# Attention softmax: exponentials evacuated from PSUM in one- and two-bank groups, with regrouped score banks, waits and probability layout

A Trainium2 kernel in raw Bass, reviewed for correctness before it was run.

## The reference

~~~python
import numpy as np
import jax
import jax.numpy as jnp
def _softmax(x, axis=-1):
    return jax.nn.softmax(x, axis=axis)
def _gelu(x):
    return jax.nn.gelu(x, approximate=True)
def _silu(x):
    return jax.nn.silu(x)
def _sigmoid(x):
    return jax.nn.sigmoid(x)
def _layernorm(x, axis=-1, eps=1e-05):
    m = jnp.mean(x, axis=axis, keepdims=True)
    v = jnp.var(x, axis=axis, keepdims=True)
    return (x - m) / jnp.sqrt(v + eps)
def _scatter_add(tgt, idx, src, axis=0):
    return tgt.at[idx].add(src)
def _segment_sum(src, seg, n):
    return jax.ops.segment_sum(src, seg, n)
kernel_name = 'mk_adaln_d1_jaxref_r8_61d2ea'
def setup_inputs(seed: int=0):
    np.random.seed(seed)
    _w = jnp.asarray
    def _L0_attn_setup():
        import jax, jax.numpy as jnp
        import numpy as np
        NUM_HEAD = 16
        D_Q = 64
        D_KV = 64
        ROPE_BASE = 10000.0
        def _cos_sin(seq_len, dim):
            pos = jnp.arange(seq_len, dtype=jnp.float32)[:, None]
            ids = jnp.arange(dim // 2, dtype=jnp.float32)
            theta = ROPE_BASE ** (-2.0 * ids) / (dim // 2)
            r = pos * theta[None, :]
            return (jnp.cos(r), jnp.sin(r))
        def _rope(x, cos, sin):
            b, s, d = x.shape
            xv = x.reshape(b, s, d // 2, 2)
            x0, x1 = (xv[..., 0], xv[..., 1])
            out = jnp.stack([x0 * cos - x1 * sin, x1 * cos + x0 * sin], axis=-1)
            return out.reshape(b, s, d)
        key = jax.random.key(seed)
        ks = jax.random.split(key, 10)
        d_model, d_q, d_kv = (128, D_Q, D_KV)
        b, s = (2, 256)
        w = lambda k, i, o: jax.random.normal(k, (i, o), dtype=jnp.float32) * 0.02
        return {'x': jax.random.normal(ks[0], (b, s, d_model), dtype=jnp.float32), 'Wd_q_w': w(ks[1], d_model, d_q), 'Wd_q_b': jnp.zeros((d_q,), jnp.float32), 'Wu_q_w': w(ks[2], d_q, d_model), 'Wu_q_b': jnp.zeros((d_model,), jnp.float32), 'Wq_r_w': w(ks[3], d_q, d_model), 'Wq_r_b': jnp.zeros((d_model,), jnp.float32), 'Wk_r_w': w(ks[4], d_model, d_model), 'Wk_r_b': jnp.zeros((d_model,), jnp.float32), 'Wd_kv_w': w(ks[5], d_model, d_kv), 'Wd_kv_b': jnp.zeros((d_kv,), jnp.float32), 'Wu_k_w': w(ks[6], d_kv, d_model), 'Wu_k_b': jnp.zeros((d_model,), jnp.float32), 'Wu_v_w': w(ks[7], d_kv, d_model), 'Wu_v_b': jnp.zeros((d_model,), jnp.float32), 'Wo_w': w(ks[8], d_model, d_model), 'Wo_b': jnp.zeros((d_model,), jnp.float32)}
    _L0_attn_in = _L0_attn_setup()
    def _L0_ffn_setup():
        import jax, jax.numpy as jnp
        import numpy as np
        B, L, H, E, FF, C = (4, 256, 128, 8, 512, 2)
        key = jax.random.key(seed)
        ks = jax.random.split(key, 6)
        s = 0.02
        return {'x': jax.random.normal(ks[0], (B, L, H), dtype=jnp.float32), 'Wg': jax.random.normal(ks[1], (H, E), dtype=jnp.float32) * s, 'W1': jax.random.normal(ks[2], (E, H, FF), dtype=jnp.float32) * s, 'b1': jnp.zeros((E, FF), dtype=jnp.float32), 'W2': jax.random.normal(ks[3], (E, FF, H), dtype=jnp.float32) * s, 'b2': jnp.zeros((E, H), dtype=jnp.float32)}
    _L0_ffn_in = _L0_ffn_setup()
    _L0_c = _w((lambda *s: np.random.randn(*s).astype(np.float32) * 0.05)(4, 128))
    _L0_wmod = _w((lambda *s: np.random.randn(*s).astype(np.float32) * 0.05)(128, 6 * 128) * 128 ** (-0.5))
    _d = {'L0_attn_x': _L0_attn_in['x'], 'L0_attn_Wd_q_w': _L0_attn_in['Wd_q_w'], 'L0_attn_Wd_q_b': _L0_attn_in['Wd_q_b'], 'L0_attn_Wu_q_w': _L0_attn_in['Wu_q_w'], 'L0_attn_Wu_q_b': _L0_attn_in['Wu_q_b'], 'L0_attn_Wq_r_w': _L0_attn_in['Wq_r_w'], 'L0_attn_Wq_r_b': _L0_attn_in['Wq_r_b'], 'L0_attn_Wk_r_w': _L0_attn_in['Wk_r_w'], 'L0_attn_Wk_r_b': _L0_attn_in['Wk_r_b'], 'L0_attn_Wd_kv_w': _L0_attn_in['Wd_kv_w'], 'L0_attn_Wd_kv_b': _L0_attn_in['Wd_kv_b'], 'L0_attn_Wu_k_w': _L0_attn_in['Wu_k_w'], 'L0_attn_Wu_k_b': _L0_attn_in['Wu_k_b'], 'L0_attn_Wu_v_w': _L0_attn_in['Wu_v_w'], 'L0_attn_Wu_v_b': _L0_attn_in['Wu_v_b'], 'L0_attn_Wo_w': _L0_attn_in['Wo_w'], 'L0_attn_Wo_b': _L0_attn_in['Wo_b'], 'L0_ffn_Wg': _L0_ffn_in['Wg'], 'L0_ffn_W1': _L0_ffn_in['W1'], 'L0_ffn_b1': _L0_ffn_in['b1'], 'L0_ffn_W2': _L0_ffn_in['W2'], 'L0_ffn_b2': _L0_ffn_in['b2'], 'L0_c': _L0_c, 'L0_wmod': _L0_wmod}
    _x0 = _d['L0_attn_x']
    _d['L0_attn_x'] = jax.random.normal(jax.random.fold_in(jax.random.key(seed), 1), (4, 512, 128), dtype=_x0.dtype)
    del _x0
    return _d
def reference(L0_attn_x, L0_attn_Wd_q_w, L0_attn_Wd_q_b, L0_attn_Wu_q_w, L0_attn_Wu_q_b, L0_attn_Wq_r_w, L0_attn_Wq_r_b, L0_attn_Wk_r_w, L0_attn_Wk_r_b, L0_attn_Wd_kv_w, L0_attn_Wd_kv_b, L0_attn_Wu_k_w, L0_attn_Wu_k_b, L0_attn_Wu_v_w, L0_attn_Wu_v_b, L0_attn_Wo_w, L0_attn_Wo_b, L0_ffn_Wg, L0_ffn_W1, L0_ffn_b1, L0_ffn_W2, L0_ffn_b2, L0_c, L0_wmod):
    def _L0_attn_ref(x, Wd_q_w, Wd_q_b, Wu_q_w, Wu_q_b, Wq_r_w, Wq_r_b, Wk_r_w, Wk_r_b, Wd_kv_w, Wd_kv_b, Wu_k_w, Wu_k_b, Wu_v_w, Wu_v_b, Wo_w, Wo_b):
        import jax, jax.numpy as jnp
        import numpy as np
        NUM_HEAD = 16
        D_Q = 64
        D_KV = 64
        ROPE_BASE = 10000.0
        def _cos_sin(seq_len, dim):
            pos = jnp.arange(seq_len, dtype=jnp.float32)[:, None]
            ids = jnp.arange(dim // 2, dtype=jnp.float32)
            theta = ROPE_BASE ** (-2.0 * ids) / (dim // 2)
            r = pos * theta[None, :]
            return (jnp.cos(r), jnp.sin(r))
        def _rope(x, cos, sin):
            b, s, d = x.shape
            xv = x.reshape(b, s, d // 2, 2)
            x0, x1 = (xv[..., 0], xv[..., 1])
            out = jnp.stack([x0 * cos - x1 * sin, x1 * cos + x0 * sin], axis=-1)
            return out.reshape(b, s, d)
        b, s, d_model = x.shape
        h = NUM_HEAD
        hd = d_model // h
        scale = jnp.sqrt(jnp.float32(h + D_KV + D_Q))
        def heads(t):
            return t.reshape(b, s, h, hd).transpose(0, 2, 1, 3)
        cos, sin = _cos_sin(s, d_model)
        ct_q = x @ Wd_q_w + Wd_q_b
        qt_c = heads(ct_q @ Wu_q_w + Wu_q_b)
        qt_r = heads(_rope(ct_q @ Wq_r_w + Wq_r_b, cos, sin))
        query = qt_c + qt_r
        ct_kv = x @ Wd_kv_w + Wd_kv_b
        kt_c = heads(ct_kv @ Wu_k_w + Wu_k_b)
        kt_r = heads(_rope(x @ Wk_r_w + Wk_r_b, cos, sin))
        key = kt_c + kt_r
        value = heads(ct_kv @ Wu_v_w + Wu_v_b)
        attn = jnp.einsum('bhqd,bhkd->bhqk', query, key) / scale
        attn = jax.nn.softmax(attn, axis=-1)
        out = jnp.einsum('bhqk,bhkd->bhqd', attn, value)
        out = out.transpose(0, 2, 1, 3).reshape(b, s, d_model)
        return out @ Wo_w + Wo_b
    def _L0_ffn_ref(x, Wg, W1, b1, W2, b2):
        import jax, jax.numpy as jnp
        import numpy as np
        B, L, H, E, FF, C = (4, 256, 128, 8, 512, 2)
        b, l, h = x.shape
        e = Wg.shape[1]
        n = b * l
        k = min(max(int(n * C / e), 1), n)
        xt = x.reshape(n, h)
        S = jax.nn.sigmoid(xt @ Wg).T
        G, I = jax.lax.top_k(S, k)
        ex = xt[I]
        hid = jax.nn.gelu(jnp.einsum('ekh,ehf->ekf', ex, W1) + b1[:, None, :], approximate=False)
        out = (jnp.einsum('ekf,efh->ekh', hid, W2) + b2[:, None, :]) * G[..., None]
        new_x = jnp.zeros_like(xt).at[I.reshape(-1)].add(out.reshape(-1, h))
        return new_x.reshape(b, l, h)
    x = L0_attn_x
    mod = (_silu(L0_c) @ L0_wmod).reshape(L0_c.shape[0], 6, 1, -1)
    sa, ca, ga, sb, cb, gb = (mod[:, 0], mod[:, 1], mod[:, 2], mod[:, 3], mod[:, 4], mod[:, 5])
    ga = (2 * (ga >= 0) - 1) * jnp.maximum(jnp.abs(ga), 0.25)
    gb = (2 * (gb >= 0) - 1) * jnp.maximum(jnp.abs(gb), 0.25)
    h = _layernorm(x, axis=-1) * (1 + ca) + sa
    x = x + ga * _L0_attn_ref(h, L0_attn_Wd_q_w, L0_attn_Wd_q_b, L0_attn_Wu_q_w, L0_attn_Wu_q_b, L0_attn_Wq_r_w, L0_attn_Wq_r_b, L0_attn_Wk_r_w, L0_attn_Wk_r_b, L0_attn_Wd_kv_w, L0_attn_Wd_kv_b, L0_attn_Wu_k_w, L0_attn_Wu_k_b, L0_attn_Wu_v_w, L0_attn_Wu_v_b, L0_attn_Wo_w, L0_attn_Wo_b)
    h = _layernorm(x, axis=-1) * (1 + cb) + sb
    x = x + gb * _L0_ffn_ref(h, L0_ffn_Wg, L0_ffn_W1, L0_ffn_b1, L0_ffn_W2, L0_ffn_b2)
    return x
_drawn_inputs = setup_inputs
def setup_inputs(seed=0):
    import zlib
    import numpy as np
    out = dict(_drawn_inputs(seed))
    spreads = {'L0_attn_Wd_q_b': (0.0, 0.8),
     'L0_attn_Wu_q_b': (0.0, 0.8),
     'L0_attn_Wq_r_b': (0.0, 0.8),
     'L0_attn_Wk_r_b': (0.0, 0.8),
     'L0_attn_Wd_kv_b': (0.0, 0.8),
     'L0_attn_Wu_k_b': (0.0, 0.8),
     'L0_attn_Wu_v_b': (0.0, 0.8),
     'L0_attn_Wo_b': (0.0, 0.314),
     'L0_ffn_b1': (0.0, 0.8),
     'L0_ffn_b2': (0.0, 0.404)}
    factors = {'L0_attn_Wd_q_w': 8.0,
     'L0_attn_Wu_q_w': 8.0,
     'L0_attn_Wq_r_w': 8.0,
     'L0_attn_Wk_r_w': 8.0,
     'L0_attn_Wd_kv_w': 8.0,
     'L0_attn_Wu_k_w': 8.0,
     'L0_attn_Wu_v_w': 8.0,
     'L0_attn_Wo_w': 8.0,
     'L0_ffn_Wg': 2.796,
     'L0_ffn_W1': 5.222,
     'L0_ffn_W2': 4.752}
    for name, (base, spread) in spreads.items():
        noise = np.random.default_rng([zlib.crc32(name.encode()), seed]).standard_normal(out[name].shape)
        drawn = base * np.exp(spread * noise) if base else spread * noise
        out[name] = jnp.asarray(drawn.astype(out[name].dtype))
    for name, factor in factors.items():
        out[name] = (out[name] * factor).astype(out[name].dtype)
    return out
~~~

## The kernel before

This version passed the check below.

Parts that the change does not touch are left out, as marked.

~~~python
import numpy as np
import concourse.bass as bass
from concourse import mybir
from contextlib import ExitStack
NB, L, D = 4, 512, 128
NT = NB * L
NH, HD = 16, 8
DC = 64
TC = L // 128
NS = NB * NH // 4
NE, FF, CAP = 8, 512, 2
TOP = NT * CAP // NE
FC = FF // 128
SC = TOP // 128
SCALE = 1.0 / 12.0
EPS = 1e-5
PART_Q = [0, 0, 0, 1, 1, 2]
PART_K = [1, 0, 2, 0, 1, 0]
PR = 8 * len(PART_Q)
HW = D + NE + D
ROUNDS = 15
EXACT = 10
EXP_BANKS = [(4, 5)[n] if n < 2 else (4, 5, 7)[(n + 1) % 3] for n in range(2 * 2 * TC)]
TURN_BANKS, LAST_TURN = (0, 2), 7
CHUNKS, SLOT_BANK = ((0, 2), (2, NE)), (2, 6)
M_GA, M_SB, M_CB, M_GB = range(4)
def build(nc, t, out):
    fp32, bf16, fp16, i32 = mybir.dt.float32, mybir.dt.bfloat16, mybir.dt.float16, mybir.dt.int32
    ACT = mybir.ActivationFunctionType
    ALU = mybir.AluOpType
    AX = mybir.AxisListType
    ds = bass.ds
    qs_dram = nc.dram_tensor("q_parts", [NB, len(PART_Q), 2, HD, 8, L], bf16, kind="Internal").ap()
    ks_dram = nc.dram_tensor("k_parts", [NB, len(PART_Q), 2, HD, 8, L], bf16, kind="Internal").ap()
    rows_dram = nc.dram_tensor("rows", [NT, HW], fp32, kind="Internal").ap()
    ctx = ExitStack()
    with ctx:
        def sb(name, shape, dt=fp32):
            return ctx.enter_context(nc.sbuf_tensor(name, shape, dt))
        def sem(name):
            return ctx.enter_context(nc.semaphore(name))
        X = sb("X", [128, NB * TC, D])
        cT = sb("cT", [D, NB])
        wmod = sb("wmod", [D, 6 * D])
        w_x = sb("w_x", [D, 3 * D])
        w_ct = sb("w_ct", [128, 5 * D])
        bcol = sb("bcol", [D, 7])
        bv_row = sb("bv_row", [128, D])
        bo_row = sb("bo_row", [128, D])
        cos_t = sb("cos_t", [D, L])
        sin_t = sb("sin_t", [D, L])
        wo = sb("wo", [D, D])
        wg = sb("wg", [D, NE])
        wg_wide = sb("wg_wide", [D, 15 + 128])
        ident = sb("ident", [128, 128])
        se = sb("se", [D, 4, NB])
        modcol = sb("modcol", [D, 4, NB])
        modrow = sb("modrow", [128, NB, 4 * D])
        wo_g = sb("wo_g", [D, NB, D])
        bo_g = sb("bo_g", [128, NB, D])
        stat = sb("stat", [128, NB * TC, 6])
        mv = sb("mv", [128, NB * TC, 2])
        var = sb("var", [128, NB * TC])
        rstd = sb("rstd", [128, NB * TC])
        mhalf = sb("mhalf", [128, NB * TC])
        Vall = sb("Vall", [128, NB, 4, TC, 32])
        QB, KB = (sb(n, [128, 4, 2, L], bf16) for n in ("QB", "KB"))
        mx = sb("mx", [128, 2, 16])
        mxn, mxr = (sb(n, [16, 128]) for n in ("mxn", "mxr"))
        mxp = sb("mxp", [16, 2, 3, 128], bf16)
        big = sb("big", [128, 2 * 4 * TC * L])
        PT = big[:, :].rearrange("p (u j c q) -> p u j c q", u=2, j=4, c=TC)
        VA = sb("VA", [128, 2, TC, 4, 32])
        osb = sb("osb", [128, L])
        rs = sb("rs", [128, 16])
        An = sb("An", [128, NB, TC, 4, 32])
        def carve():
            at = [0]
            def view(*shape, dt=fp32):
                n = int(np.prod(shape)) * (4 if dt in (fp32, i32) else 2) // 4
                v = big[:, at[0]:at[0] + n]
                at[0] += n
                assert at[0] <= 2 * 4 * TC * L
                v = v if dt == fp32 else v.bitcast(dt)
                names = "abcd"[:len(shape)]
                return v.rearrange(f"p ({' '.join(names)}) -> p {' '.join(names)}", **dict(zip(names, shape)))
            return view
        view = carve()
        xn = view(NB * TC, D)
        hT, ct = view(NB, L), view(NB, L)
        kcs, kss, kad, kf, kr = (view(L) for _ in range(5))
        qcs, qss, qad, qu, qf, qr = (view(L) for _ in range(6))
        kp, qp = view(2, 3, L, dt=bf16), view(2, 3, L, dt=bf16)
        def flat(buf, letters):
            axes = " ".join(letters)
            return buf[:].rearrange(f"p {axes} -> p ({axes})")
        x2 = X
        aT = flat(QB, "abt")[:, 0:4 * L].bitcast(fp32).rearrange("p (u t) -> p u t", t=L)
        xn2 = flat(KB, "abt")[:, 0:4 * L].bitcast(fp32).rearrange("p (u c d) -> p u c d", u=2, c=TC)
        h2T = sb("h2T", [D, 2, L])
        rw = sb("rw", [128, NB * TC, D + NE])
# ... lines 102 to 108 left out
        NSEG = 128 // NE
        NSEG_ACT = 13
# ... lines 111 to 131 left out
        ps = ctx.enter_context(nc.psum_tensor("ps", [128, 8, 512], fp32))
# ... lines 133 to 149 left out
        l_e = [sem(f"l_e{r}") for r in range(4)]
        s_mx, s_mxd, s_mt, s_mn, s_pp, s_parts = (
            sem(n) for n in ("s_mx", "s_mxd", "s_mt", "s_mn", "s_pp", "s_parts"))
        s_sc, s_ex, s_va, s_pv, s_oe, s_ot, s_rs, s_no = (
# ... lines 154 to 179 left out
        def _(sp):
# ... lines 181 to 199 left out
            def store_parts(b, u):
                for buf, dram, order, done, w in ((kp, ks_dram, PART_K, s_kl, w_k),
# ... lines 202 to 204 left out
                    for p in range(3):
                        at = [j for j in range(len(order)) if order[j] == p]
                        step = at[1] - at[0] if len(at) > 1 else 1
                        sp.dma_start(
                            places[:, at[0]:at[-1] + 1:step, :],
                            buf[:, u, p, :].unsqueeze(1).to_broadcast([128, len(at), L])).then_inc(w[u], 16)
            def load_group(q, r):
                for buf, part in ((KB, ks_dram), (QB, qs_dram)):
                    for half in range(2):
                        b = slice(q, q + 1) if isinstance(q, int) else ds(q, 1)
                        src = part[b, :, half, :, 2 * r:2 * r + 2, :]
                        rows = slice(64 * half, 64 * half + PR)
                        sp.dma_start(buf[rows, r], src.rearrange("o j d i t -> (o j) d (i t)")).then_inc(l_g[r], 16)
            def load_max(s, r):
                sp.wait_ge(s_parts, s + 1)
                for half in range(2):
                    for p in range(3):
                        at = 64 * half + PR + p
                        sp.dma_start(QB[at:at + 1, r].rearrange("p i q -> p (i q)"),
                                     mxp[8 * half:8 * half + 8, r % 2, p, :]).then_inc(l_e[r], 16)
            def step(q, r, more_group=True):
                s = q * 4 + r
                if more_group:
                    sp.wait_ge(s_sc, 16 * s)
                    load_group(q + (r + 3) // 4, (r + 3) % 4)
                load_max(s + 1, (r + 1) % 4)
# ... lines 231 to 283 left out
        def _(pool):
# ... lines 285 to 290 left out
            for b in range(NB):
                t4 = slice(b * TC, (b + 1) * TC)
                pool.wait_ge(s_ln, b + 1)
                nc.gpsimd.tensor_tensor(rstd[:, t4], var[:, t4], mhalf[:, t4], ALU.pow).then_inc(s_rstd, 1)
            nc.gpsimd.memset(KB[:], 1.0).then_inc(s_one, 1)
            nc.gpsimd.memset(VA[:], 0.0).then_inc(s_prep, 1)
            pool.wait_ge(s_prep, 1)
            nc.gpsimd.memset(VA[:, :, :, :, HD:HD + 1], 1.0).then_inc(s_prep, 1)
            nc.gpsimd.memset(ones[:], 1.0).then_inc(s_ones, 1)
            nc.gpsimd.memset(wg_wide[:], 0.0).then_inc(s_prep, 1)
# ... lines 301 to 304 left out
            def rotate_q(b):
                pool.wait_ge(s_qt, b + 2)
                nc.gpsimd.tensor_tensor(qad[:], qcs[:], qss[:], ALU.add).then_inc(s_qad, 1)
            def parts_q(b, u, more=True):
                pool.wait_ge(s_qad, b + 2)
                pool.wait_ge(s_u, b + 2)
# ... lines 311 to 333 left out
            def max_parts(s, u):
                if not (isinstance(s, int) and s < 2):
                    pool.wait_ge(s_sc, 16 * (s - 2) + 1)
                pool.wait_ge(s_mn, s + 1)
                pool.sem_inc(s_held, 1)
                nc.gpsimd.tensor_copy(mxp[:, u, 0, :], mxn[:]).then_inc(s_pp, 1)
# ... lines 340 to 367 left out
            def rows_2(b):
                pool.wait_ge(s_xn2, b + 1)
                rows = rw[:, b * TC:(b + 1) * TC, 0:D]
                scale, shift = (modrow[:, b:b + 1, m * D:(m + 1) * D].to_broadcast([128, TC, D]) for m in (M_CB, M_SB))
                nc.gpsimd.tensor_tensor(rows, xn2[:, b % 2], scale, ALU.mult).then_inc(s_xm2, 1)
                pool.wait_ge(s_xm2, b + 1)
                nc.gpsimd.tensor_tensor(rows, rows, shift, ALU.add).then_inc(s_h2, 1)
            rstd_2(0)
            rstd_2(1)
# ... lines 377 to 391 left out
            def scatter(e):
                if e > 0:
                    pool.wait_ge(w_sc[(e - 1) % 2], (e - 1) // 2 * 64 + 64)
                for c in range(SC):
                    if c % (SC // 2) == 0:
                        pool.wait_ge(s_yo, 2 * e + c // (SC // 2) + 1)
                    pool.indirect_dma_start(
                        out=out_rows, out_offset=bass.IndirectOffsetOnAxis(ap=idx[:, e, c:c + 1], axis=0),
                        in_=ys[:, e % 2, c, :], in_offset=None, compute_op=ALU.add).then_inc(w_sc[e % 2], 16)
            pool.wait_ge(w_gb, 16 * NB)
            pool.wait_ge(w_row, 16)
            pool.wait_ge(w_out, 16 * NB)
            for e in range(4):
                pool.wait_ge(s_idx, 4 if e < 2 else 8)
                gather(e)
            for e in range(NE):
                scatter(e)
                if e + 4 < NE - 1:
                    gather(e + 4)
                elif e + 4 == NE - 1:
                    gather(NE - 1, range(SC // 2))
                elif e + 4 == NE:
                    gather(NE - 1, range(SC // 2, SC))
            for u in range(2):
                pool.wait_ge(w_sc[u], 64 * (NE // 2))
        @block.scalar
        def _(act):
            act.wait_ge(l_c, 32)
            nc.scalar.activation(se[:, 0, :], cT[:], ACT.Exp, scale=-1.0).then_inc(s_silu, 1)
            def modrow_out(b):
                act.wait_ge(s_mod, b + 2)
# ... lines 423 to 426 left out
            def h_out(b):
                act.wait_ge(s_T, b + 1)
                nc.scalar.activation(hT[:, b, :], ps[:, 6 + b % 2, :], ACT.Identity,
                                     bias=modcol[:, 0, b:b + 1], scale=modcol[:, 1, b:b + 1]).then_inc(s_hT, 1)
            def ct_out(b):
                act.wait_ge(s_CT, b + 1)
# ... lines 433 to 447 left out
                    act.wait_ge(s_qc, b + 1)
                    act.wait_ge(s_qf, b + 1)
                    nc.scalar.activation(qu[:], ps[:, 4, :], ACT.Identity, bias=bcol[:, 1:2]).then_inc(s_u, 1)
                    act.wait_ge(s_kr, b + 1)
                    nc.scalar.activation(kp[:, u, 1, :], kr[:], ACT.Copy).then_inc(s_km, 1)
                    act.wait_ge(s_qf, b + 2)
                    act.wait_ge(w_q[u], it * 48 + 16)
                    nc.scalar.activation(qp[:, u, 0, :], qf[:], ACT.Copy).then_inc(s_qh, 1)
                    act.wait_ge(s_qr, b + 1)
                    nc.scalar.activation(qp[:, u, 1, :], qr[:], ACT.Copy).then_inc(s_qm, 1)
            def max_out(s):
                act.wait_ge(s_mt, s + 1)
                if not (isinstance(s, int) and s == 0):
                    act.wait_ge(s_parts, s)
                nc.scalar.activation(mxn[:], ps[0:16, 7, 0:128], ACT.Copy).then_inc(s_mn, 1)
            def out_copy(s):
                act.wait_ge(s_pv, s + 1)
                if not (isinstance(s, int) and s == 0):
                    act.wait_ge(s_ot, s)
                nc.scalar.activation(osb[:], ps[:, 6, :], ACT.Copy).then_inc(s_oe, 1)
            def gates_out(b):
                act.wait_ge(s_gl, b + 1)
                cols = slice(b * TC * NE, (b + 1) * TC * NE)
                nc.scalar.activation(ge[:, cols], ps[:, 1, cols], ACT.Exp, scale=-1.0).then_inc(s_ge, 1)
            def step(s, u, prev=True, more_max=True, last=False, banks=EXP_BANKS):
                for n in range(16):
                    if n == 0 and prev:
                        out_copy(s - 2)
                    if n == 2 and more_max:
                        max_out(s + 1)
                    if n == 9 and last:
                        out_copy(14)
                    if n in (7, 13) and last:
                        gates_out(n // 8)
                    i, kc, half = n // 8, (n // 2) % 4, n % 2
                    if n == 0 and not (isinstance(s, int) and s < 2):
                        act.wait_ge(s_pv, s - 1)
                    act.wait_ge(s_sc, 16 * s + n + 1)
                    nc.scalar.activation(PT[:, u, 2 * i + half, kc, :], ps[:, banks[n], :], ACT.Exp,
                                         scale=SCALE).then_inc(s_ex, 1)
            max_out(0)
            max_out(1)
            step(0, 0, prev=False, more_max=False)
            step(1, 1, prev=False)
            with act.Fori(1, NS // 2 - 1) as it:
                step(it * 2, 0)
                step(it * 2 + 1, 1)
            step(14, 0, banks=(4, 5) * 8)
            step(15, 1, more_max=False, last=True, banks=(4, 5) * 8)
            out_copy(15)
            gates_out(2)
            act.wait_ge(s_lg, 1)
            nc.scalar.activation(sv, ps[:, 3, 0:128], ACT.Exp, scale=-1.0).then_inc(s_sig, 1)
            gates_out(3)
            act.wait_ge(l_top, 16 * 8)
            nc.scalar.activation(tok32[:], tok16[:], ACT.Copy).then_inc(s_tok, 1)
            act.wait_ge(s_ones, 1)
            nc.scalar.activation(warm[:], ones[:, 0:1], ACT.Gelu)
            for n, (first, last) in enumerate(CHUNKS):
                if n == 1:
                    a_n = one_a[:, first * NSEG:last * NSEG, :].rearrange("p (e s) a -> p e s a", s=NSEG)
                    act.wait_ge(s_tok, 1)
                    act.wait_ge(s_one_a, 1)
                    for s in range(NSEG_ACT):
                        ins = nc.scalar.activation(a_n[:, :, s, :], a_n[:, :, s, :], ACT.Copy, scale=tok32[:, s:s + 1])
                    ins.then_inc(s_one_t, 1)
                act.wait_ge(s_slot, 3 * n + 1)
                cols = slice(first * 32, last * 32)
                nc.scalar.activation(slots[0:16, cols], ps[0:16, SLOT_BANK[n], cols], ACT.Copy).then_inc(s_slot, 1)
            act.wait_ge(l_top, 16 * 8)
            def gelu(e, u):
                if not (isinstance(e, int) and e < 2):
                    act.wait_ge(s_dn, (e - 1) * 2)
                for f in range(FC):
                    act.wait_ge(s_up, e * FC + f + 1)
                    bias = b1c[:, e, f:f + 1] if isinstance(e, int) else b1c[:, ds(e, 1), f]
                    nc.scalar.activation(hid[:, u, f, :], ps[:, 1 + f, :], ACT.Gelu, bias=bias).then_inc(s_gelu, 1)
            gelu(0, 0)
# ... lines 526 to 530 left out
        def _(dve):
# ... lines 532 to 556 left out
            dve.wait_ge(s_mod, 1)
            cols = ps[:, 4, 0:4 * NB].rearrange("p (j b) -> p j b", b=NB)
            nc.vector.tensor_copy(modcol[:, 0:4:2, :], cols[:, 0:4:2, :]).then_inc(s_modc, 1)
            nc.vector.tensor_scalar_add(modcol[:, 1:4:2, :], cols[:, 1:4:2, :], 1.0).then_inc(s_modc, 1)
            for b in range(1, NB):
                moments(b)
# ... lines 563 to 566 left out
            def gates_prep(n):
# ... lines 568 to 573 left out
                dve.wait_ge(s_gp, 4 * n + 2)
                nc.vector.scalar_tensor_tensor(out=mag_n, in0=mag_n, scalar=0.125, in1=sgn_n, op0=ALU.max,
                                               op1=ALU.mult).then_inc(s_gp, 1)
                nc.vector.tensor_scalar(cb[:, b2], cb[:, b2], 1.0, None, ALU.add)
                dve.wait_ge(s_gp, 4 * n + 3)
                nc.vector.tensor_scalar(v, mag_n, 4.0, None, ALU.mult).then_inc(s_gp, 1)
                dve.wait_ge(s_gp, 4 * n + 4)
                nc.vector.tensor_tensor(wo_g[:, b2], ga[:, b2], wo[:].unsqueeze(1).to_broadcast([D, 2, D]), ALU.mult)
# ... lines 582 to 595 left out
            def rotate_k(b):
# ... lines 597 to 599 left out
                nc.vector.scalar_tensor_tensor(out=kss[:], in0=ps[:, 3, :], scalar=bcol[:, 6:7], in1=sin_t[:],
                                               op0=ALU.add, op1=ALU.mult).then_inc(s_kt, 1)
            def parts_k(b, u, more=True):
                dve.wait_ge(s_kt, b + 2)
                nc.vector.tensor_tensor(kad[:], kcs[:], kss[:], ALU.add).then_inc(s_kad, 1)
# ... lines 605 to 624 left out
                nc.vector.tensor_tensor(kp[:, u, 2, :], kr[:], kp[:, u, 1, :], ALU.subtract).then_inc(s_kl, 1)
            def normed(s, bank):
                dve.wait_ge(s_ot, s + 1)
                o = ps[:, bank, :].rearrange("p (a d) -> p a d", d=32)
# ... lines 629 to 637 left out
            def maxima(s, u, n):
# ... lines 639 to 641 left out
                nc.vector.tensor_reduce(mx[:, u, :].rearrange("p (h a) -> p h a", h=2)[:, :, n],
                                        ps[:, max_bank(u, n):max_bank(u, n) + 2, :], AX.X, ALU.max,
                                        negate=True).then_inc(s_mxd, 1)
            def step(s, u, prev=True, more_max=True):
                for n in range(8):
                    if n == TC and prev:
# ... lines 648 to 650 left out
            def residual(b):
# ... lines 652 to 654 left out
                nc.vector.tensor_tensor(x2[:, rows], ps[:, 1, :].rearrange("p (c d) -> p c d", c=TC),
                                        X[:, rows, :], ALU.add).then_inc(s_x2, 1)
                dve.wait_ge(s_x2, b + 1)
                for n in t4:
# ... lines 659 to 664 left out
                dve.wait_ge(s_st2, b * 2 + 2)
                nc.vector.tensor_scalar_add(var2[:, rows], mv2[:, rows, 1], EPS).then_inc(s_v2, 1)
            def normed_2(b):
                dve.wait_ge(s_r2, b + 1)
# ... lines 669 to 687 left out
            def gates_in(b):
                cols = slice(b * TC * NE, (b + 1) * TC * NE)
                dve.wait_ge(s_ge, b + 1)
                nc.vector.tensor_scalar_add(ge[:, cols], ge[:, cols], 1.0).then_inc(s_g1, 1)
                dve.wait_ge(s_g1, b + 1)
                nc.vector.reciprocal(rw[:, b * TC:(b + 1) * TC, D:D + NE],
                                     ge[:, cols].rearrange("p (n e) -> p n e", e=NE)).then_inc(s_g, 1)
            rotate_k(0)
            with dve.Fori(0, NB // 2 - 1) as it:
# ... lines 697 to 760 left out
            for k in range(EXACT, ROUNDS):
# ... lines 762 to 765 left out
                reach(k)
                nc.vector.tensor_scalar(found, reached, scale_t[:, k:k + 1], None, ALU.mult).then_inc(s_found, 1)
                dve.wait_ge(s_found, k - EXACT + 1)
                nc.vector.scalar_tensor_tensor(
# ... lines 770 to 861 left out
        def _(pe):
            mm = nc.tensor.matmul
            pe.wait_ge(s_silu, 4)
            for j, m in enumerate((0, 1, 3, 4)):
                ins = mm(ps[:, 4, j * NB:(j + 1) * NB], wmod[:, m * D:(m + 1) * D], se[:, 3, :], start=True, stop=True)
            ins.then_inc(s_mod, 1)
            def modrows(b):
                if b >= 2:
                    pe.wait_ge(s_modr, b - 1)
                mm(ps[:, 2 + b % 2, :], se[:, 3, b:b + 1].to_broadcast([D, 128]), wmod[:, 2 * D:6 * D],
                   start=True, stop=True).then_inc(s_mod, 1)
            modrows(0)
            modrows(1)
            pe.wait_ge(l_id, 16)
            pe.wait_ge(s_modc, 2)
            for n in range(NB + 2):
# ... lines 878 to 886 left out
                if 1 <= n <= NB:
# ... lines 888 to 891 left out
                    if b >= 2:
                        pe.wait_ge(s_ct, b - 1)
                    mm(ps[:, b % 2, :], w_x[:, 0:D], hT[:, b, :], start=True, stop=True).then_inc(s_CT, 1)
                if n >= 2:
                    b = n - 2
# ... lines 897 to 899 left out
                    for c in range(TC):
                        ins = mm(ps[:, 4 + b % 2, c * 128:(c + 1) * 128], ct[64:128, b, c * 128:(c + 1) * 128],
                                 w_ct[64:128, 4 * D:5 * D], start=True, stop=True)
                    ins.then_inc(s_V, 1)
                if 2 <= n < NB:
                    modrows(n)
            pe.wait_ge(s_modr, NB)
            with pe.Fori(0, NB) as b:
                h_b = hT[:, ds(b, 1), :].rearrange("p o t -> p (o t)")
                c_b = ct[:, ds(b, 1), :].rearrange("p o t -> p (o t)")
                pe.wait_ge(s_kt, b + 1)
                mm(ps[:, 2, :], w_x[:, D:2 * D], h_b, start=True, stop=True)
                mm(ps[:, 3, :], w_x[:, 2 * D:3 * D], h_b, start=True, stop=True).then_inc(s_kAB, 1)
                pe.wait_ge(s_vd, NB)
                pe.wait_ge(s_kf, b + 1)
                mm(ps[:, 5, :], w_ct[:, 3 * D:4 * D], c_b, start=True, stop=True).then_inc(s_kc, 1)
                pe.wait_ge(s_qt, b + 1)
                mm(ps[:, 6, :], w_ct[:, D:2 * D], c_b, start=True, stop=True)
                mm(ps[:, 7, :], w_ct[:, 2 * D:3 * D], c_b, start=True, stop=True).then_inc(s_qAB, 1)
                pe.wait_ge(s_u, b + 1)
                mm(ps[:, 4, :], w_ct[:, 0:D], c_b, start=True, stop=True).then_inc(s_qc, 1)
            def max_unit(q, r, n):
                s, u = q * 4 + r, r % 2
                i, qc = n // 4, n % 4
                if n == 0:
                    pe.wait_ge(l_g[r], (q + 1) * 64)
                if n == TC + 1:
                    if not (isinstance(s, int) and s < 4):
                        pe.wait_ge(s_no, s - 3)
                elif not (isinstance(s, int) and 8 * s + n < 2):
                    pe.wait_ge(s_mxd, 8 * s + n - (n != TC))
                for half in range(2):
                    rows = slice(64 * half, 64 * half + PR)
                    ins = mm(ps[:, max_bank(u, n) + half, :], QB[rows, r, i, qc * 128:(qc + 1) * 128],
                             KB[rows, r, i, :], start=True, stop=True)
                ins.then_inc(s_mx, 1)
            def max_turn(s, u):
                pe.wait_ge(s_mxd, 8 * s + 8)
                if not (isinstance(s, int) and s == 0):
                    pe.wait_ge(s_mn, s)
                nc.tensor.transpose(ps[0:16, 7, 0:128], mx[:, u, :], ident[:]).then_inc(s_mt, 1)
            def exp_unit(q, r, n, banks=EXP_BANKS):
                s = q * 4 + r
                i, kc, half = n // 8, (n // 2) % 4, n % 2
                if n == 0:
                    pe.wait_ge(l_e[r], (q + 1) * 96)
                if banks is EXP_BANKS and n == 4:
                    pe.wait_ge(s_mn, s + 2)
                elif banks is EXP_BANKS and n > 4:
                    pe.wait_ge(s_ex, 16 * s + n - 2)
                elif not (isinstance(s, int) and 16 * s + n < 2):
                    pe.wait_ge(s_ex, 16 * s + n - 1)
                rows = slice(64 * half, 64 * half + PR + 3)
                mm(ps[:, banks[n], :], KB[rows, r, i, kc * 128:(kc + 1) * 128], QB[rows, r, i, :],
                   start=True, stop=True).then_inc(s_sc, 1)
            def weigh(s, u, kc, cols=slice(0, L)):
                if cols.start:
                    pass
                else:
                    pe.wait_ge(s_ex, 16 * s + 2 * kc + 10)
                if kc == 0 and not cols.start:
                    pe.wait_ge(s_va, s + 1)
                    if not (isinstance(s, int) and s == 0):
                        pe.wait_ge(s_oe, s)
                for j in range(4):
                    ins = mm(ps[32 * j:32 * j + 32, 6, cols], VA[:, u, kc, j, :], PT[:, u, j, kc, cols],
                             start=kc == 0 and not cols.start, stop=kc == TC - 1 and cols.stop == L)
                if kc == TC - 1 and cols.stop == L:
                    ins.then_inc(s_pv, 1)
            def out_turn(s, bank):
                pe.wait_ge(s_oe, s + 1)
                if bank == LAST_TURN:
                    pe.wait_ge(s_mn, NS)
                    pe.wait_ge(s_no, s)
                else:
                    pe.wait_ge(s_mxd, 8 * s + 8 * 4 + TC - 1)
                for c in range(TC):
                    ins = nc.tensor.transpose(ps[:, bank, c * 128:(c + 1) * 128], osb[:, c * 128:(c + 1) * 128], ident[:])
                ins.then_inc(s_ot, 1)
            def turn_a(b):
                pe.wait_ge(s_no, 4 * b + 4)
                if b >= 1:
                    pe.wait_ge(s_aTe, b)
                for c in range(TC):
                    ins = nc.tensor.transpose(ps[:, 0, c * 128:(c + 1) * 128],
                                              An[:, b, c].rearrange("p g d -> p (g d)"), ident[:])
                ins.then_inc(s_aT, 1)
            def project(b):
                pe.wait_ge(s_aTe, b + 1)
                if b >= 1:
# ... lines 990 to 992 left out
                for c in range(TC):
                    ins = mm(ps[:, 1, c * 128:(c + 1) * 128], aT[:, b % 2, c * 128:(c + 1) * 128],
                             wo_g[:, b, :], start=True, stop=True)
                ins.then_inc(s_y, 1)
            def turn_h(b):
# ... lines 998 to 1003 left out
            def route_top(b):
                pe.wait_ge(s_h2e, b + 1)
                for c in range(TC):
                    n = b * TC + c
                    ins = mm(ps[:, 3, 0:128], wg_wide[:, 15 - n:143 - n], h2T[:, b % 2, c * 128:(c + 1) * 128],
                             start=n == 0, stop=n == NB * TC - 1)
                if b == NB - 1:
                    ins.then_inc(s_lg, 1)
            def route_gates(b):
                pe.wait_ge(s_x2, max(b, NB - 2) + 1)
                if b >= 1:
                    pe.wait_ge(s_ge, b)
                for c in range(TC):
                    n = b * TC + c
                    ins = mm(ps[:, 1, n * NE:(n + 1) * NE], h2T[:, b % 2, c * 128:(c + 1) * 128], wg[:],
                             start=True, stop=True)
                ins.then_inc(s_gl, 1)
            def keep_warm(n):
                for _ in range(n):
                    mm(ps[:, 4, :], ident[:], wmod[:, 0:512], start=True, stop=True)
            def beside_14(n):
                for at, stage, b in ((0, turn_a, 0), (1, project, 0), (2, turn_a, 1), (4, project, 1),
                                     (5, turn_a, 2), (7, project, 2)):
                    if n == at:
                        stage(b)
            warm_x = ones[:].bitcast(bf16)
            def stay_warm(n):
                for _ in range(n):
                    mm(ps[:, 6, 0:256], warm_x[:, 0:128], warm_x, start=True, stop=True)
            def step(q, r, prev=True, prev2=True, more_max=True, turn=True, beside=None, banks=EXP_BANKS):
                s, u = q * 4 + r, r % 2
                for n in range(8):
                    if n == 1 and turn:
                        max_turn(s + 1, 1 - u)
                    if n == 4 and prev2:
                        out_turn(s - 2, TURN_BANKS[u] if more_max else LAST_TURN)
                    if more_max:
                        max_unit(q + (r + 2) // 4, (r + 2) % 4, n)
                    exp_unit(q, r, 2 * n, banks)
                    exp_unit(q, r, 2 * n + 1, banks)
                    if prev:
                        weigh(s - 1, 1 - u, n // 2, slice(n % 2 * (L // 2), (n % 2 + 1) * (L // 2)))
                    if beside is not None:
                        beside(n)
            pe.wait_ge(s_kt, NB + 1)
            for n in range(8):
                max_unit(0, 0, n)
            for done in (s_kf, s_u, s_qt):
                pe.wait_ge(done, NB + 1)
            max_turn(0, 0)
            pe.wait_ge(s_ones, 1)
            for n in range(8):
                max_unit(0, 1, n)
                stay_warm(4)
            max_turn(1, 1)
            step(0, 0, prev=False, prev2=False, turn=False, beside=lambda n: stay_warm(4))
            step(0, 1, prev2=False)
            step(0, 2)
            step(0, 3)
            with pe.Fori(1, NB - 1) as q:
                for r in range(4):
                    step(q, r)
            step(3, 0)
            step(3, 1)
            pe.wait_ge(s_mxd, 8 * NS)
            pe.wait_ge(s_gate, 2)
            pe.wait_ge(s_prep, 4)
            step(3, 2, more_max=False, beside=beside_14, banks=(4, 5) * 8)
            for n in range(8):
                if n == 4:
                    out_turn(13, LAST_TURN)
                exp_unit(3, 3, 2 * n, (4, 5) * 8)
                exp_unit(3, 3, 2 * n + 1, (4, 5) * 8)
                if n < TC:
                    weigh(14, 0, n)
                elif n > TC:
                    weigh(15, 1, n - TC - 1)
                if n in (0, 3, 7):
                    turn_h(n // 3)
                elif n in (2, 5):
                    route_top(n // 3)
                    route_gates(n // 3)
                elif n == 6:
                    out_turn(14, LAST_TURN)
            weigh(15, 1, TC - 1)
            route_top(2)
            out_turn(15, LAST_TURN)
            route_gates(2)
            turn_a(3)
            project(3)
            keep_warm(1)
            turn_h(3)
            route_top(3)
            route_gates(3)
            pe.wait_ge(l_top, 16 * 8)
            with pe.Fori(0, ROUNDS // 5) as it:
                for v in range(5):
                    pe.wait_ge(s_cnt, it * 5 + v + 1)
                    mm(ps[:, 0, 0:3], same_e[:], cnt3, start=True, stop=True).then_inc(s_tot, 1)
            pe.wait_ge(s_sel, 1)
            mm(ps[:, 0, 0:1], same_e[:], cnt_gt, start=True, stop=True)
            mm(ps[:, 0, 1:2], lower[:], ep[:, 127:128], start=True, stop=True).then_inc(s_selp, 1)
            pe.wait_ge(s_sel, 2)
            mm(ps[:, 0, 2:3], lower[:], pp[:, 127:128], start=True, stop=True).then_inc(s_selp, 1)
            pe.wait_ge(s_sel, 3)
            pe.wait_ge(s_ge, NB)
            nc.tensor.transpose(ps[:, 1, 0:128], junk, ident[:]).then_inc(s_selp, 1)
            def turn(e, u):
                pe.wait_ge(g_in[u], (e // 2 + 1) * 64)
                if not (isinstance(e, int) and e == 0):
                    pe.wait_ge(s_gx, e)
                for c in range(SC):
                    ins = nc.tensor.transpose(ps[:, 0, c * 128:(c + 1) * 128], ex[:, u, c, 0:D], ident[:])
                ins.then_inc(s_gt, 1)
            def up(e, u, chunks):
# ... lines 1119 to 1121 left out
                for f in chunks:
                    if not (isinstance(e, int) and e == 0):
                        pe.wait_ge(s_gelu, (e - 1) * FC + f + 1)
                    mm(ps[:, 1 + f, :], w1s[:, u, f * 128:(f + 1) * 128], exT[:, u, :],
                       start=True, stop=True).then_inc(s_up, 1)
            TURN_AT = 5
            for n, (first, last) in enumerate(CHUNKS):
                if n == 1:
                    keep_warm(4)
                pe.wait_ge(s_one_ab, n + 1)
                if n == 1:
                    pe.wait_ge(s_one_t, 1)
                for e in range(first, last):
                    if n == 1 and e == TURN_AT:
                        turn(0, 0)
                    for s in range(NSEG):
                        ins = mm(ps[0:16, SLOT_BANK[n], 32 * e:32 * e + 32], one_a[:, e * NSEG + s, :],
                                 one_b[:, e * NSEG + s, :], start=s == 0, stop=s == NSEG - 1)
                ins.then_inc(s_slot, 1)
                pe.wait_ge(s_slot, 3 * n + 2)
                for e in range(first, last):
                    ins = nc.tensor.transpose(ps[0:32, SLOT_BANK[n] + 1, 16 * e:16 * e + 16],
                                              slots[0:16, 32 * e:32 * e + 32], ident[0:16, 0:16])
                ins.then_inc(s_slot, 1)
            def down(e, u):
                pe.wait_ge(s_gelu, e * FC + FC)
                pe.wait_ge(l_w2[u], (e // 2 + 1) * 16)
                for c in range(SC):
                    h, at = c // (SC // 2), c % (SC // 2)
                    if at == 0 and not (isinstance(e, int) and e == 0):
                        pe.wait_ge(s_yb, e * 2 + h - 1)
                    for f in range(FC):
                        ins = mm(ps[:, 5 + h, at * 128:(at + 1) * 128], hid[:, u, f, c * 128:(c + 1) * 128],
                                 w2s[:, u, f, :], start=f == 0, stop=f == FC - 1)
                    if at == SC // 2 - 1:
# ... lines 1157 to 1180 left out
def kernel(**inputs):
# ... lines 1182 to 1192 left out
    arrays = {
# ... lines 1194 to 1211 left out
        "scale_t": np.tile(2.0 ** (2 * np.arange(ROUNDS - 1, -1, -1)), (128, 1)).astype(np.float32),
        "cand_t": np.tile(np.append(np.array([1, 2, 3, 0]) * 4 ** np.arange(ROUNDS - 1, -1, -1)[:, None], [[0] * 4], 0),
                          (128, 1, 1)).astype(np.int32),
        "iota32": np.tile(np.arange(32), (128, 1)).astype(np.float16),
# ... lines 1216 to 1219 left out
    t = {k: nc.dram_tensor("in_" + k, list(v.shape), mybir.dt.from_np(v.dtype), kind="ExternalInput").ap()
         for k, v in arrays.items()}
    out = nc.dram_tensor("out", [NB, L, D], mybir.dt.float32, kind="ExternalOutput").ap()
# ... lines 1223 to 1226 left out
~~~

## The change

The change cuts the number of ScalarE `Exp` instructions in an attention step that uses `EXP_GROUPS` from sixteen to ten by letting one `Exp` cover two adjacent PSUM banks. Score tiles of a width-two group go to banks 4 and 5, and single tiles go to bank 7, which they share with the transposed row maxima. `PT` is laid out in score order so that a group's output is contiguous. `s_ex` counts tiles rather than instructions, so the waits of the weighting matmuls stay as they are, and the maxima turn and its evacuation move later in the step.

~~~diff
--- before.py
+++ after.py
@@ -19,9 +19,11 @@
 PR = 8 * len(PART_Q)
 HW = D + NE + D
 ROUNDS = 15
 EXACT = 10
-EXP_BANKS = [(4, 5)[n] if n < 2 else (4, 5, 7)[(n + 1) % 3] for n in range(2 * 2 * TC)]
+EXP_GROUPS = ((0, 2), (2, 1), (3, 2), (5, 2), (7, 1), (8, 2), (10, 1), (11, 2), (13, 1), (14, 2))
+EXP_SINGLE = tuple((n, 1) for n in range(2 * 2 * TC))
+MAX_OUT_AT = 5
 TURN_BANKS, LAST_TURN = (0, 2), 7
 CHUNKS, SLOT_BANK = ((0, 2), (2, NE)), (2, 6)
 M_GA, M_SB, M_CB, M_GB = range(4)
 def build(nc, t, out):
@@ -68,9 +70,9 @@
         mx = sb("mx", [128, 2, 16])
         mxn, mxr = (sb(n, [16, 128]) for n in ("mxn", "mxr"))
         mxp = sb("mxp", [16, 2, 3, 128], bf16)
         big = sb("big", [128, 2 * 4 * TC * L])
-        PT = big[:, :].rearrange("p (u j c q) -> p u j c q", u=2, j=4, c=TC)
+        PT = big[:, :].rearrange("p (u n q) -> p u n q", u=2, n=4 * TC)
         VA = sb("VA", [128, 2, TC, 4, 32])
         osb = sb("osb", [128, L])
         rs = sb("rs", [128, 16])
         An = sb("An", [128, NB, TC, 4, 32])
@@ -468,33 +470,33 @@
             def gates_out(b):
                 act.wait_ge(s_gl, b + 1)
                 cols = slice(b * TC * NE, (b + 1) * TC * NE)
                 nc.scalar.activation(ge[:, cols], ps[:, 1, cols], ACT.Exp, scale=-1.0).then_inc(s_ge, 1)
-            def step(s, u, prev=True, more_max=True, last=False, banks=EXP_BANKS):
-                for n in range(16):
+            def step(s, u, prev=True, more_max=True, last=False, groups=EXP_GROUPS):
+                for n, width in groups:
                     if n == 0 and prev:
                         out_copy(s - 2)
-                    if n == 2 and more_max:
+                    if n == MAX_OUT_AT and more_max:
                         max_out(s + 1)
                     if n == 9 and last:
                         out_copy(14)
                     if n in (7, 13) and last:
                         gates_out(n // 8)
-                    i, kc, half = n // 8, (n // 2) % 4, n % 2
                     if n == 0 and not (isinstance(s, int) and s < 2):
                         act.wait_ge(s_pv, s - 1)
-                    act.wait_ge(s_sc, 16 * s + n + 1)
-                    nc.scalar.activation(PT[:, u, 2 * i + half, kc, :], ps[:, banks[n], :], ACT.Exp,
-                                         scale=SCALE).then_inc(s_ex, 1)
+                    act.wait_ge(s_sc, 16 * s + n + width)
+                    bank = 4 + n % 2 if groups is EXP_SINGLE else 4 if width == 2 else 7
+                    nc.scalar.activation(PT[:, u, n:n + width, :], ps[:, bank:bank + width, :], ACT.Exp,
+                                         scale=SCALE).then_inc(s_ex, width)
             max_out(0)
             max_out(1)
             step(0, 0, prev=False, more_max=False)
             step(1, 1, prev=False)
             with act.Fori(1, NS // 2 - 1) as it:
                 step(it * 2, 0)
                 step(it * 2 + 1, 1)
-            step(14, 0, banks=(4, 5) * 8)
-            step(15, 1, more_max=False, last=True, banks=(4, 5) * 8)
+            step(14, 0, groups=EXP_SINGLE)
+            step(15, 1, more_max=False, last=True, groups=EXP_SINGLE)
             out_copy(15)
             gates_out(2)
             act.wait_ge(s_lg, 1)
             nc.scalar.activation(sv, ps[:, 3, 0:128], ACT.Exp, scale=-1.0).then_inc(s_sig, 1)
@@ -936,22 +938,35 @@
             def max_turn(s, u):
                 pe.wait_ge(s_mxd, 8 * s + 8)
                 if not (isinstance(s, int) and s == 0):
                     pe.wait_ge(s_mn, s)
+                if not (isinstance(s, int) and (s < 2 or s == NS - 1)):
+                    pe.wait_ge(s_ex, 16 * (s - 1) + 3)
                 nc.tensor.transpose(ps[0:16, 7, 0:128], mx[:, u, :], ident[:]).then_inc(s_mt, 1)
-            def exp_unit(q, r, n, banks=EXP_BANKS):
+            def exp_unit(q, r, n, groups=EXP_GROUPS):
                 s = q * 4 + r
                 i, kc, half = n // 8, (n // 2) % 4, n % 2
                 if n == 0:
                     pe.wait_ge(l_e[r], (q + 1) * 96)
-                if banks is EXP_BANKS and n == 4:
-                    pe.wait_ge(s_mn, s + 2)
-                elif banks is EXP_BANKS and n > 4:
-                    pe.wait_ge(s_ex, 16 * s + n - 2)
-                elif not (isinstance(s, int) and 16 * s + n < 2):
+                first = isinstance(s, int) and s == 0
+                if groups is EXP_SINGLE:
+                    bank = 4 + n % 2
                     pe.wait_ge(s_ex, 16 * s + n - 1)
+                else:
+                    at = next(g for g, (m, w) in enumerate(groups) if m <= n < m + w)
+                    m, width = groups[at]
+                    bank = 7 if width == 1 else 4 + n - m
+                    if n == 7:
+                        pe.wait_ge(s_mn, s + 2)
+                    elif n == m and at >= 2:
+                        k = max(g for g in range(at) if groups[g][1] == width)
+                        pe.wait_ge(s_ex, 16 * s + sum(groups[k]))
+                    elif n == 0 and not first:
+                        pe.wait_ge(s_ex, 16 * s)
+                    elif n == 2 and not first:
+                        pe.wait_ge(s_ex, 16 * s - 2)
                 rows = slice(64 * half, 64 * half + PR + 3)
-                mm(ps[:, banks[n], :], KB[rows, r, i, kc * 128:(kc + 1) * 128], QB[rows, r, i, :],
+                mm(ps[:, bank, :], KB[rows, r, i, kc * 128:(kc + 1) * 128], QB[rows, r, i, :],
                    start=True, stop=True).then_inc(s_sc, 1)
             def weigh(s, u, kc, cols=slice(0, L)):
                 if cols.start:
                     pass
@@ -961,9 +976,9 @@
                     pe.wait_ge(s_va, s + 1)
                     if not (isinstance(s, int) and s == 0):
                         pe.wait_ge(s_oe, s)
                 for j in range(4):
-                    ins = mm(ps[32 * j:32 * j + 32, 6, cols], VA[:, u, kc, j, :], PT[:, u, j, kc, cols],
+                    ins = mm(ps[32 * j:32 * j + 32, 6, cols], VA[:, u, kc, j, :], PT[:, u, 2 * TC * (j // 2) + 2 * kc + j % 2, cols],
                              start=kc == 0 and not cols.start, stop=kc == TC - 1 and cols.stop == L)
                 if kc == TC - 1 and cols.stop == L:
                     ins.then_inc(s_pv, 1)
             def out_turn(s, bank):
@@ -1029,19 +1044,19 @@
             warm_x = ones[:].bitcast(bf16)
             def stay_warm(n):
                 for _ in range(n):
                     mm(ps[:, 6, 0:256], warm_x[:, 0:128], warm_x, start=True, stop=True)
-            def step(q, r, prev=True, prev2=True, more_max=True, turn=True, beside=None, banks=EXP_BANKS):
+            def step(q, r, prev=True, prev2=True, more_max=True, turn=True, beside=None, groups=EXP_GROUPS):
                 s, u = q * 4 + r, r % 2
                 for n in range(8):
-                    if n == 1 and turn:
+                    if n == 2 and turn:
                         max_turn(s + 1, 1 - u)
                     if n == 4 and prev2:
                         out_turn(s - 2, TURN_BANKS[u] if more_max else LAST_TURN)
                     if more_max:
                         max_unit(q + (r + 2) // 4, (r + 2) % 4, n)
-                    exp_unit(q, r, 2 * n, banks)
-                    exp_unit(q, r, 2 * n + 1, banks)
+                    exp_unit(q, r, 2 * n, groups)
+                    exp_unit(q, r, 2 * n + 1, groups)
                     if prev:
                         weigh(s - 1, 1 - u, n // 2, slice(n % 2 * (L // 2), (n % 2 + 1) * (L // 2)))
                     if beside is not None:
                         beside(n)
@@ -1067,14 +1082,14 @@
             step(3, 1)
             pe.wait_ge(s_mxd, 8 * NS)
             pe.wait_ge(s_gate, 2)
             pe.wait_ge(s_prep, 4)
-            step(3, 2, more_max=False, beside=beside_14, banks=(4, 5) * 8)
+            step(3, 2, more_max=False, beside=beside_14, groups=EXP_SINGLE)
             for n in range(8):
                 if n == 4:
                     out_turn(13, LAST_TURN)
-                exp_unit(3, 3, 2 * n, (4, 5) * 8)
-                exp_unit(3, 3, 2 * n + 1, (4, 5) * 8)
+                exp_unit(3, 3, 2 * n, EXP_SINGLE)
+                exp_unit(3, 3, 2 * n + 1, EXP_SINGLE)
                 if n < TC:
                     weigh(14, 0, n)
                 elif n > TC:
                     weigh(15, 1, n - TC - 1)
~~~

## The check

The check is the build for the chip, then a run in the instruction-level simulator with its race detector on. The run must end, and the outputs must be finite and agree with the reference within bounds. The ways it can end:

A. it passes
B. a data race: two accesses to the same memory (SBUF, PSUM or DRAM) that nothing orders, a PSUM bank conflict among them
C. a semaphore race: a wait that different increments can meet, or an increment or clear that is not ordered with a wait and can change what the wait sees
D. deadlock or hang: instructions wait on each other for ever, whether the build finds the cycle, the simulator stops, or the run times out
E. NaN or inf turns up in an output or on the way
F. wrong values: finite, but they differ from the reference by more than the check allows
G. a read of memory that was never written or still holds another tile's data, or an access out of bounds
H. the build refuses the kernel: no space, an operand or instruction that the hardware rules do not allow, or a check of the builder such as low-precision accumulation
I. the chip stops the program with an error

## The review, before the run

**Group table and layout.** The widths of `EXP_GROUPS` sum to 16. Both engines derive the same banks: pairs use 4 and 5, singles use 7. `PT[:, u, n]` has n = 8i + 2kc + half, and `weigh` reads `2 * TC * (j // 2) + 2 * kc + j % 2`, which is the same number for j = 2i + half. Safe.

**`PT` ordering.** `weigh` waits for 16s+10, +12, +14 and +16. After groups starting at 8, 10, 11, 13 and 14, `s_ex` stands at 10, 11, 13, 14 and 16, so every wait covers the tiles read. Reuse of `PT[:, u]` is held by `s_pv >= s - 1`. Safe.

**Two-bank read.** The Trainium skill's advanced details page allows one instruction to read several PSUM banks. The operand is [128, 2, 512], and DVE already reduces two banks at once. The increment of 2 on a compute semaphore is unusual, and the skill's main page says compute semaphores step by 1, so a small build risk remains.

**Banks 4 and 5.**
- Tile 0 waits for `16 * s`, so the last pair of the previous step is done.
- Tiles 3, 5, 8, 11 and 14 wait for +2, +5, +7, +10 and +13, each the end of the previous pair.
- The second tile of a pair follows on the same queue.
- On the change to `EXP_SINGLE` at s = 14, the wait for 223 is met only by 222→224, when the last pair ends.

Safe.

**Bank 7 in steps s ≥ 1.**
- Tile 2 waits for `16 * s - 2`, the end of the previous step's tile 13. ScalarE runs `max_out(s)` before that, so its read is covered too.
- `max_turn(s + 1)` waits for 16s+3, the end of tile 2's exponential.
- Tile 7 waits for `s_mn >= s + 2`.
- Tiles 10 and 13 wait for +8 and +11.
- For the turn of 15, which skips the new wait, tile 3 of step 14 has already waited for `s_ex` 226, past tile 13 of step 13.

Safe.

**Bank 7 in step 0, the least trusted place.** TensorE runs `max_turn(1, 1)`, which writes `ps[0:16, 7, 0:128]`, then enters `step(0, 0, ..., turn=False)`. ScalarE reads that region in `max_out(1)`, after `s_mt >= 2` and `s_parts >= 1`.

Tile 2 now goes to bank 7, but its wait stands under `elif n == 2 and not first`, and `first` is true at s = 0. Between the turn and tile 2, TensorE waits for these only:
- `l_g[2] >= 64`, a group load.
- `s_mxd >= 15` and then 16, both already met before the turn.
- `l_e[0] >= 96`, the loads of step 0's maxima, which follow `s_parts >= 1`.

`max_out(1)` itself starts after `s_parts >= 1`, so that signal cannot prove it has finished. None of the waits implies `s_mn >= 2`.

The old table put the first bank-7 tile at n = 4, behind `pe.wait_ge(s_mn, s + 2)` with no exception for step 0. The new equivalent stands at n = 7, five tiles too late for this write. So a full-bank matmul write and a ScalarE read of partitions 0–15 are unordered. The skill's PSUM page says such a meeting in one bank and quadrant raises a collision.

By timing, `max_out(1)` probably ends first, because several matmuls and `stay_warm(4)` lie between. Values would then be right, but a detector that follows semaphores still sees no order.

**Deadlock.** `max_turn(s + 1)` needs only the first two groups. `max_out(s + 1)` at n = 5 needs that turn, which precedes tile 4. Tile 7 needs `max_out`, which stands before the group (5, 2). There is no cycle. `out_turn(12, 7)` needs `s_mn >= 16`, and `max_out(15)` at n = 5 gives it before tile 8.

**Overlay on `big`.** Each `u` half covers the same words as before. Their earlier users finish before tile 0 through `s_kf`, `s_u`, `s_qt` and the load chain. Only the order inside a half changed.

**Numerics.** The same exponentials run with the same scale. Nothing new is read unwritten.

Chances: A 0.15, B 0.73, C 0.02, D 0.03, E 0.01, F 0.01, G 0.01, H 0.03, I 0.01.

Forecast: B

## The result

The version failed with a data race.

~~~text
PsumBankConflict: PSUM bank conflict (core 0): Activation READ(ps) and the earlier PE WRITE(ps) both use PSUM bank 7, partitions 0-31, and nothing orders them: the earlier instruction is PE instruction #145 and engine Activation is only synchronized with PE instructions through #134. Two engines may not access one 2048-byte PSUM bank within the same 32-partition quadrant at the same time, reads included and whether or not their bytes overlap (here partitions 0-127 on PE and 0-15 on Activation): the bank is one single-ported RAM per partition and the hardware does not arbitrate. On trn2 the NEFF runs to completion and NRT reports TRAINIUM_NC_ERROR_TYPE_PSUM_COLLISION (NRT_EXEC_COMPLETED_WITH_ERR, code 1004), a colliding read can return corrupted data and a colliding Activation or DVE write is mostly dropped; measured for every pairing of a PE write, an Activation read or write and a DVE read or write in one block, clean across quadrants and across banks. Order the two with a semaphore wait, or put them on different banks. (neuron-cc's scheduler fences such pairs, in a pass concourse does not run; Tile serializes the accesses to each PSUM bank.)
Prior Instruction I-2361 :  PE Matmult out=[dt.float32@ps_set+3584:[[4096, 128], [1, 512]]] in=[dt.bfloat16@QB_set:[[4096, 51], [1, 512]], dt.bfloat16@KB_set+128:[[4096, 51], [1, 128]]] start_tensor_calc=True stop_tensor_calc=True tile_size=(64, 128) tile_position=(0, 0)  update:S[s_sc]++1
Current Instruction I-938 : ACT Activation wait:S[s_parts]>=1 out=[dt.float32@mxn_set:[[128, 16], [1, 128]]] in=[dt.float32@ps_set+3584:[[4096, 16], [1, 128]], 0, 1, 0] func=ActivationFunctionType.Copy  update:S[s_mn]++1
~~~

## The repair

A later version passed the same check. Against the failing version:

~~~diff
--- before.py
+++ after.py
@@ -949,26 +949,30 @@
                     pe.wait_ge(l_e[r], (q + 1) * 96)
                 first = isinstance(s, int) and s == 0
                 if groups is EXP_SINGLE:
                     bank = 4 + n % 2
                     pe.wait_ge(s_ex, 16 * s + n - 1)
                 else:
                     at = next(g for g, (m, w) in enumerate(groups) if m <= n < m + w)
                     m, width = groups[at]
                     bank = 7 if width == 1 else 4 + n - m
-                    if n == 7:
+                    if n == 7 and first:
+                        pe.wait_ge(s_ex, 3)
+                    elif n == 7:
                         pe.wait_ge(s_mn, s + 2)
                     elif n == m and at >= 2:
                         k = max(g for g in range(at) if groups[g][1] == width)
                         pe.wait_ge(s_ex, 16 * s + sum(groups[k]))
                     elif n == 0 and not first:
                         pe.wait_ge(s_ex, 16 * s)
-                    elif n == 2 and not first:
+                    elif n == 2 and first:
+                        pe.wait_ge(s_mn, 2)
+                    elif n == 2:
                         pe.wait_ge(s_ex, 16 * s - 2)
                 rows = slice(64 * half, 64 * half + PR + 3)
                 mm(ps[:, bank, :], KB[rows, r, i, kc * 128:(kc + 1) * 128], QB[rows, r, i, :],
                    start=True, stop=True).then_inc(s_sc, 1)
             def weigh(s, u, kc, cols=slice(0, L)):
                 if cols.start:
                     pass
                 else:
                     pe.wait_ge(s_ex, 16 * s + 2 * kc + 10)
~~~

## Which parts matter

Each of these was run through the same check:

- only the part of the repair at lines 958 to 958 (from `if n == 7:`) of the failing version: failed with a data race, as before
- only the part of the repair at lines 965 to 965 (from `elif n == 2 and not first:`) of the failing version: passed the check

## Why

**The fault.** In `exp_unit`, tile 2 of step 0 writes bank 7 with no wait of its own. The group table makes tile 2 a single, so `bank = 7 if width == 1 else 4 + n - m` gives 7. Its only branch is `elif n == 2 and not first:`, and `first` is true at s = 0. The condition skips the wait because no earlier exponential has used bank 7. Bank 7 has a second tenant, however: the transposed row maxima.

**Order of events.** TensorE runs `max_turn(1, 1)`, which writes `ps[0:16, 7, 0:128]`, and then enters `step(0, 0, ..., turn=False)`. ScalarE reads that region in `max_out(1)`, once `s_mt >= 2` and `s_parts >= 1`, and then increments `s_mn` to 2.

Between the turn and tile 2, TensorE waits for `l_g[2] >= 64`, for `s_mxd` at 15 and 16, and for `l_e[0] >= 96`. None of these follows `max_out(1)`. The turn itself waited for `s_mxd >= 16` and `s_mn >= 1`.

**The message.**
- The prior instruction writes `ps_set+3584`, and 3584 = 7 × 512, which is bank 7. It reads 51 rows (`PR + 3`) and `KB_set+128`, so r = 0, i = 0, kc = 1, half = 0, which is n = 2.
- The current instruction is a Copy into `mxn` that waits for `s_parts` at 1, which is `max_out(1)`.
- If only matmuls and transposes are numbered, then after the turn come two matmuls of `max_unit`, tiles 0 and 1, four of `stay_warm(4)`, two of `max_unit` and tile 2. That makes 11, and 134 + 11 = 145, which matches both numbers in the message.

The passing version had its first bank-7 tile at n = 4, behind `pe.wait_ge(s_mn, s + 2)`, which held at step 0 too. The change moved the first bank-7 tile to n = 2 and put the `s_mn` wait at n = 7.

**The repair.** `elif n == 2 and first:` with `pe.wait_ge(s_mn, 2)` makes tile 2 wait until `max_out(1)` has read the bank. Alone it passed the check. It is a real semaphore order between reader and writer, so it cures the fault.

It adds no cycle. In code order `max_out(1)` stands before every score-tile exponential on ScalarE, and the turn it waits for stands before tile 2 on TensorE. The `s_parts >= 1` it also needs already gates the loads behind tile 0.

The other part, `if n == 7 and first:` with `pe.wait_ge(s_ex, 3)`, failed alone with the same race, because it acts five tiles after the conflict. It is not needed for the check. Tile 7 must follow the exponential of tile 2, and tile 5 already waits for `s_ex` at 5 (group 2 is `(3, 2)`, whose sum is 5) ahead of it on TensorE.

**Not settled.** The tool places the write before the read. No run shows what values `mxn` would then have held, or whether the output would have left its bounds.

## On a chip

It could do harm: the Trainium skill's PSUM page says that a TensorE write meeting a ScalarE read in one bank and quadrant raises a collision error, and that the reader mostly gets wrong data. Even without an overlap in time, a write that lands first replaces maxima that `max_out(1)` has yet to read, as the code shows. Whether the two actually meet on a chip depends on timing that no run above shows.

## The review in hindsight

The review forecast the right letter and named the right pair of instructions. The deciding step was to treat step 0 separately for bank 7, list every wait between `max_turn(1, 1)` and tile 2, and find that "None of the waits implies `s_mn >= 2`". Comparing with the old table, where the first bank-7 tile stood behind the `s_mn` wait at n = 4, confirmed it.

One step was weak: "By timing, `max_out(1)` probably ends first, because several matmuls and `stay_warm(4)` lie between." No times were worked out for it. The tool lists the matmul as the prior instruction and the ScalarE read as the current one. The code does not prove the guess: `max_out(1)` also waits for `s_mt >= 2`, the increment of the very transpose after which TensorE goes on to tile 2 without waiting for the reader, so the reader has no sure lead. The inference "Values would then be right" rested on that guess and is not shown by any run.

## What to carry to other kernels

When a change moves work to another PSUM bank, list every tenant of that bank and find, for the first write of each, the wait that proves the previous tenant's read has finished. For a first-trip exception, check whether any other kind of user came before the loop and, if so, which other wait orders it; "no earlier tile of this kind" is not enough. If the first use of a bank moves earlier in the code, the wait that guarded it, or another that proves the same, has to come before the new place. Two engines that share a bank and a 32-partition quadrant with nothing ordering them are already in conflict, whichever bytes are touched.
